# A change to a kernel

A Trainium2 kernel in Tile for eight cores. Each change is traced through the code before it is run; then its result is given, and at the end why.

## The kernel

This version passes the check below.

~~~python
import numpy as np
import ml_dtypes
from concourse import mybir
import concourse.bass as bass
from concourse.libnrt import PhysicalAddress
from concourse.replica_groups import get_dma_mask_from_physical, logical_to_physical_core_id
A = mybir.AluOpType
AF = mybir.ActivationFunctionType
AX = mybir.AxisListType
BF = mybir.dt.bfloat16
F16 = mybir.dt.float16
F32 = mybir.dt.float32
G8 = [list(range(8))]
BIG = 1.0e30
BIGK = 30000.0
N = 513
W = 128
LNSET = "natural_log_exp_and_others"
def input_shard_spec():
    return {"L0_attn_x": ("core_a", ("core_b", "hbm"), None)}
def _core_table():
    t = np.zeros((8, 128, 48), np.float32)
    for r in range(8):
        c = r % 4
        t[r, :, 44] = BIGK if c == 0 else 0.0
        t[r, :, 0] = 0.0 if c == 0 else 1.0
        for q in range(8):
            valid = (q // 4 == r // 4) and (q < r)
            t[r, :, 2 + q] = 0.0 if valid else BIG
            t[r, :, 10 + q] = -512.0 * (r - q) if valid else 0.0
            t[r, :, 18 + q] = 1.0 if valid else 0.0
            t[r, :, 26 + q] = 0.0 if valid else 1.0
            t[r, :, 34 + q] = 1.0 if q < r else 0.0
        if c:
            t[r, 2 * (r - 1), 42] = 1.0
            t[r, 2 * (r - 1) + 1, 43] = 1.0
    return t
def _mats():
    m = np.zeros((128, 5, 128), np.float32)
    m[:, 0] = np.eye(128)
    m[:, 1] = np.eye(128) - 1.0 / 128
    m[:, 2] = 1.0 / 128
    m[:, 3] = np.triu(np.ones((128, 128)), 1)
    m[:, 4] = 1.0
    return m.astype(ml_dtypes.bfloat16)
def _eye16():
    return np.stack([np.eye(128), np.ones((128, 128))], axis=1).astype(np.float16)
def _base():
    m = np.zeros((8, 64), np.float32)
    for e in range(8):
        m[:, e::8] = 512.0 * e - 2048.0
    return m.astype(ml_dtypes.bfloat16)
def _erows():
    m = np.zeros((8, 8, 128), np.float32)
    for e in range(8):
        m[e, e] = 1.0
    return m.astype(ml_dtypes.bfloat16)
VA = ["ln1_g", "ln1_b", "mix_k", "time_decay"]
VM = ["mix_v", "mix_r"]
VB = ["time_first", "ln2_g", "ln2_b", "cmix_k", "cmix_r"]
def kernel(tc, ins, outs):
    with tc.sbuf_pool(name="sb", bufs=1) as sb, tc.psum_pool(name="ps", bufs=1) as pp:
        _kernel(tc, ins, outs, sb, pp)
def _kernel(tc, ins, outs, sb, pp):
    nc = tc.nc
    V, S, P, T = nc.vector, nc.scalar, nc.gpsimd, nc.tensor
    out = outs[0]
    x0 = ins["L0_attn_x"][:, :, :].rearrange("b t c -> (b t) c")
    of = out[:, :, :].rearrange("b t c -> (b t) c")
    ctab_d = nc.inline_tensor(_core_table(), name="core_table")
    mats_d = nc.inline_tensor(_mats(), name="mats")
    eye16_d = nc.inline_tensor(_eye16(), name="eye16")
    erow_d = nc.inline_tensor(_erows(), name="erow")
    base_d = nc.inline_tensor(_base(), name="base")
    L = lambda n: ins["L0_attn_" + n]
    Fi = lambda n: ins["L0_ffn_" + n]
    def vecrow(n):
        s = L(n)
        return s[:, :, :].rearrange("a b c -> (a b) c") if len(s.shape) == 3 else s[:].rearrange("(a c) -> a c", a=1)
    def st(name, cols, dt=F32, parts=128):
        return sb.tile([parts] + (cols if isinstance(cols, list) else [cols]), dt, name=name)
    def pt(name, cols, bank, dt=F32):
        return pp.tile([128] + (cols if isinstance(cols, list) else [cols]), dt, name=name, offset=bank * 2048)
    HA, HB = (0, 257), (257, N)
    HALVES = (HA, HB)
    ex0 = st("ex0", 128, BF, parts=16)
    ex1 = st("ex1", [8, 2]); ex2 = st("ex2", [8, 2]); ex3 = st("ex3", [8, 8])
    every = [st(f"every{i}", [8, 256], BF) for i in range(2)]
    E = mybir.EngineType
    with tc.manual_schedule(engines={E.PE, E.Activation, E.DVE, E.Pool, E.SP}), \
            tc.collective(replica_groups=G8, shared_outs=[ex0[:], ex1[:], ex2[:], ex3[:], every[0][:], every[1][:]], sems=6) as cc:
        sem0, sem1, sem2, sem3, sem4, sem5 = cc.sems
        xl = st("xl", 128, BF, parts=2); x = st("x", [4, 128], BF); mats = st("mats", [5, 128], BF)
        va_ = st("va_", 128, BF, parts=8); vm_ = st("vm_", 128, BF, parts=8); vb_ = st("vb_", 128, BF, parts=8); wk = st("wk", [3, 128], BF)
        ident, cent, onesm, ltri, ones = (mats[:, i, :] for i in range(5))
        wz = st("wz", 512, BF)
        V.memset(va_[:], 0.0); V.memset(wz[:], 0.0); V.memset(vm_[:], 0.0); V.memset(vb_[:], 0.0)
        S.dma_start(out=xl[:], in_=x0[510:512, :])
        nc.sync.dma_start(out=x[:], in_=x0.rearrange("(p j) c -> p j c", j=4))
        S.dma_start(out=mats[:], in_=mats_d[:, :, :])
        for i, n in enumerate(VA):
            nc.sync.dma_start(out=va_[i:i + 1, :], in_=vecrow(n))
        S.dma_start(out=wk[:, 0, :], in_=L("w_tk")[:, :])
        S.preload_act_table_set(LNSET)
        ct = st("ct", 48)
        pid = P.partition_id()
        P.dma_start(out=ct[:], in_=ctab_d[bass.ds(pid, 1), :, :].rearrange("o p k -> p (o k)"))
        inc = cc.remote_dma_broadcast_einops(ex0[:], xl[:], remote_sem=sem0, repeat="R p f -> S (R p) f")
        cc.wait_inc(sem0, inc, acquire=[ex0[:]])
        ld = nc.sync.dma_start
        for i, n in enumerate(VM):
            ld(out=vm_[i:i + 1, :], in_=vecrow(n))
        ld(out=wk[:, 1, :], in_=L("w_tv")[:, :])
        ld(out=wk[:, 2, :], in_=L("w_tr")[:, :])
        for i, n in enumerate(VB):
            ld(out=vb_[i:i + 1, :], in_=vecrow(n))
        wg = st("wg", 8, BF); ld(out=wg[:], in_=Fi("wg")[:, :])
        wcr = st("wcr", 128, BF); ld(out=wcr[:], in_=L("w_cr")[:, :])
        wck = st("wck", 512, BF); ld(out=wck[:], in_=L("w_ck")[:, :])
        wcv = st("wcv", [4, 128], BF); ld(out=wcv[:], in_=L("w_cv")[:, :].rearrange("(p f) c -> p f c", f=4))
        base = st("base", 32, BF); P.memset(base[:], 0.0); ld(out=base[0:1, :], in_=base_d[0:1, 0:32])
        eye16 = st("eye16", [2, 128], F16); ld(out=eye16[:], in_=eye16_d[:, :, :])
        erow = st("erow", [8, 128], BF); P.memset(erow[:], 0.0); ld(out=erow[0:8, :, :], in_=erow_d[:, :, :])
        b1r = st("b1r", 512, BF); P.memset(b1r[:], 0.0); ld(out=b1r[0:8, :], in_=Fi("b1")[:, :])
        b2b = st("b2b", [8, 128], BF); ld(out=b2b[:], in_=Fi("b2")[:, :].rearrange("(o e) m -> o e m", o=1).broadcast_to([128, 8, 128]))
        w1 = st("w1", [8, 512], BF); w2 = st("w2", [8, 4, 128], BF)
        def load_experts(e):
            ld(out=w1[:, e:e + 4, :], in_=Fi("w1")[e:e + 4, :, :].rearrange("e m f -> m e f"))
            ld(out=w2[:, e:e + 4, :, :], in_=Fi("w2")[e:e + 4, :, :].rearrange("e (p f) m -> p e f m", f=4))
        wu = pt("wu", 512, 7)
        def warm(ap, n=1):
            for _ in range(n):
                T.matmul(wu[:, 0:ap.shape[1]], wz[:, 0:128], ap, start=True, stop=True)
        warm(wz[:], 9)
        epsc = st("epsc", 1); V.memset(epsc[:], 1e-5)
        c40 = st("c40", 1); V.memset(c40[:], 40.0)
        ms = st("ms", N); V.memset(ms[:, 0:1], BIGK)
        Pt = st("Pt", N, BF); V.memset(Pt[:, 0:1], 0.0)
        Aa = st("Aa", N, BF); V.memset(Aa[:, 0:1], 0.0)
        Cp = st("Cp", N, BF); V.memset(Cp[:, 0:1], 1.0)
        bs = st("bs", [5, 6]); mv = st("mv", [5, 2])
        V.memset(mv[:, 4, :], 0.0)
        for j in range(4):
            V.bn_stats(bs[:, j, :], x[:, j, :])
        for j in range(4):
            V.bn_aggr(mv[:, j, :], bs[:, j, :])
        V.bn_stats(bs[0:16, 4, :], ex0[:])
        V.bn_aggr(mv[0:16, 4, :], bs[0:16, 4, :])
        rs = st("rs", 5); nm = st("nm", 5)
        S.activation(rs[:], mv[:, :, 1], AF.Ln, bias=epsc[:])
        S.activation(rs[:], rs[:], AF.Exp, scale=-0.5)
        V.scalar_tensor_tensor(nm[:], mv[:, :, 0], -1.0, rs[:], op0=A.mult, op1=A.mult)
        xn = st("xn", [4, 128], BF); xnh = st("xnh", 128, BF, parts=16)
        for j in (0, 1):
            V.tensor_scalar(xn[:, j, :], x[:, j, :], rs[:, j:j + 1], nm[:, j:j + 1], op0=A.mult, op1=A.add)
        S.activation(xn[:, 2, :], x[:, 2, :], AF.Identity, bias=nm[:, 2:3], scale=rs[:, 2:3])
        P.tensor_scalar(xn[:, 3, :], x[:, 3, :], rs[:, 3:4], nm[:, 3:4], op0=A.mult, op1=A.add)
        pxt = pt("pxt", 512, 3, BF)
        for j in range(4):
            T.transpose(pxt[:, j * 128:(j + 1) * 128], x[:, j, :], ident)
        xT = st("xT", N, BF)
        ramp = st("ramp", N)
        P.iota(ramp[:], [[1, N]], base=0, channel_multiplier=0, allow_small_or_imprecise_dtypes=True)
        pva = pt("pva", 24, 2, BF)
        T.transpose(pva[:, 0:8], va_[:], ident[0:8, 0:8])
        vt = st("vt", 8); om = st("om", 3); vn = st("vn", 2); ctb = st("ctb", 3, BF); gm = st("gm", 2)
        V.tensor_copy(vt[:], pva[:, 0:8])
        V.tensor_scalar(om[:, 0:1], vt[:, 2:3], -1.0, 1.0, op0=A.mult, op1=A.add)
        col = {n: vt[:, i:i + 1] for i, n in enumerate(VA)}
        ph = [pt(f"ph{i}", [2, 128], i, BF) for i in range(2)]
        for j in range(4):
            T.transpose(ph[j // 2][:, j % 2, :], xn[:, j, :], ident)
        wmix = st("wmix", [8, 128], BF)
        def premix(eng, i, m, o):
            sg_, op = (-1.0, A.mult) if i == 0 else (None, A.bypass)
            eng.tensor_scalar(wmix[:, 2 * i, :], wk[:, i, :], m, sg_, op0=A.mult, op1=op)
            eng.tensor_scalar(wmix[:, 2 * i + 1, :], wk[:, i, :], o, sg_, op0=A.mult, op1=op)
        premix(V, 0, vt[:, 2:3], om[:, 0:1])
        V.tensor_scalar(xnh[:], ex0[:], rs[0:16, 4:5], nm[0:16, 4:5], op0=A.mult, op1=A.add)
        V.tensor_copy(ctb[:], ct[:, 42:45])
        V.tensor_scalar(gm[:], vt[:, 0:2], ct[:, 0:1], None, op0=A.mult)
        hT = st("hT", 514, BF)
        hv = hT[:, 2:514].rearrange("c (p j) -> c p j", j=4)
        V.tensor_scalar(hv[:, :, 0:2], ph[0][:].rearrange("c j p -> c p j"), col["ln1_g"], col["ln1_b"], op0=A.mult, op1=A.add)
        S.activation(hv[:, :, 2:4], ph[1][:].rearrange("c j p -> c p j"), AF.Identity, bias=col["ln1_b"], scale=col["ln1_g"])
        hal = pt("hal", 8, 4)
        T.matmul(hal[:, 0:2], xnh[:], ctb[0:16, 0:2], start=True, stop=True)
        T.matmul(hal[:, 2:4], ex0[:], ctb[0:16, 0:2], start=True, stop=True)
        V.tensor_scalar(hT[:, 0:2], hal[:, 0:2], gm[:, 0:1], gm[:, 1:2], op0=A.mult, op1=A.add)
        def proj(i, name, bank):
            ps = pt(name, 1024, bank)
            for lo, hi in ((0, 512), (512, 513)):
                T.matmul(ps[:, lo:hi], wmix[:, 2 * i, :], hT[:, lo + 1:hi + 1], start=True, stop=False)
                T.matmul(ps[:, lo:hi], wmix[:, 2 * i + 1, :], hT[:, lo:hi], start=False, stop=(i > 0 or lo > 0))
                if i == 0 and lo == 0:
                    T.matmul(ps[:, 0:1], ident, ctb[:, 2:3], start=False, stop=True)
            return ps
        T.transpose(pva[:, 16:24], vm_[:], ident[0:8, 0:8])
        kp = proj(0, "kp", 5)
        wramp = st("wramp", N); noff = st("noff", 8)
        V.tensor_scalar(wramp[:], ramp[:], col["time_decay"], None, op0=A.mult)
        V.tensor_scalar(noff[:], ct[:, 10:18], col["time_decay"], None, op0=A.mult)
        V.tensor_tensor(noff[:], noff[:], ct[:, 2:10], op=A.add)
        V.tensor_copy(vn[:], pva[:, 16:18])
        V.tensor_scalar(om[:, 1:3], vn[:], -1.0, 1.0, op0=A.mult, op1=A.add)
        premix(P, 2, vn[:, 1:2], om[:, 2:3])
        premix(V, 1, vn[:, 0:1], om[:, 1:2])
        S.activation(xT[:, 1:513].rearrange("c (p j) -> c p j", j=4), pxt[:].rearrange("c (j p) -> c p j", j=4), AF.Copy)
        V.tensor_copy(xT[:, 0:1], hal[:, 3:4])
        vp = proj(1, "vp", 0)
        rp = proj(2, "rp", 3)
        T.transpose(pva[:, 8:16], vb_[:], ident[0:8, 0:8])
        s1 = st("s1", 2); kwn = st("kwn", N)
        V.tensor_tensor_reduce(kwn[:, 0:512], kp[:, 0:512], wramp[:, 0:512], 1.0, BIG, A.add, A.min, accum_out=s1[:, 0:1])
        V.tensor_tensor(kwn[:, 512:513], kp[:, 512:513], wramp[:, 512:513], op=A.add)
        junk = st("junk", 512, BF)
        S.activation(junk[:], kwn[:, 0:512], AF.Exp, bias=s1[:, 0:1], scale=-1.0, accum_out=s1[:, 1:2])
        inc = cc.remote_dma_broadcast_einops(ex1[:], s1[:], remote_sem=sem1, repeat="R p f -> S p R f")
        cc.wait_inc(sem1, inc, acquire=[ex1[:]])
        d = st("d", N, F16); dp = st("dp", N, F16); dc = st("dc", N, F16)
        Ed = st("Ed", N, BF); bb = st("bb", N, BF); a_ = st("a_", N, BF); X = st("X", N, BF)
        wdec = col["time_decay"]
        def scan_ms(lo, hi):
            hi = min(hi, 512)
            V.tensor_tensor_scan(ms[:, lo + 1:hi + 1], kp[:, lo:hi], wdec.broadcast_to([128, hi - lo]),
                                 BIGK if lo == 0 else ms[:, lo:lo + 1], op0=A.min, op1=A.subtract)
        def diff(lo, hi):
            V.tensor_tensor(d[:, lo:hi], kp[:, lo:hi], ms[:, lo:hi], op=A.subtract)
            V.tensor_scalar(dp[:, lo:hi], d[:, lo:hi], 0.0, None, op0=A.max)
            V.tensor_scalar(dc[:, lo:hi], d[:, lo:hi], 40.0, None, op0=A.min)
            S.activation(bb[:, lo:hi], dp[:, lo:hi], AF.Exp, scale=-1.0)
            S.activation(Ed[:, lo:hi], dc[:, lo:hi], AF.Exp)
        def scan_pt(lo, hi):
            h2_ = min(hi, 512)
            V.tensor_scalar(a_[:, lo:hi], Ed[:, lo:hi], 1.0, None, op0=A.min)
            V.tensor_tensor_scan(Pt[:, lo + 1:h2_ + 1], a_[:, lo:h2_], bb[:, lo:h2_], 0.0 if lo == 0 else Pt[:, lo:lo + 1], op0=A.mult, op1=A.add)
        r_t = st("r_t", N); r = st("r", N, BF); vv = st("vv", N, BF)
        e1 = st("e1", 8); nmin = st("nmin", 1); e2 = st("e2", 8); pin = st("pin", 1); lin = st("lin", 1); e2s = st("e2s", 8)
        vu = st("vu", 8); eu = st("eu", 1)
        wgp = pt("wgp", 16, 2)
        wgf = st("wgf", 8); rl_ = st("rl_", [3, 16], BF)
        X1 = st("X1", N, BF); e1u = st("e1u", N, BF); t1 = st("t1", N, BF); e2v = st("e2v", N, BF)
        lx = st("lx", N); e2u = st("e2u", N, BF); lg = st("lg", N); g = st("g", N, BF)
        kwc = st("kwc", N); Ein = st("Ein", N, BF)
        CL = 1.0e18
        s2 = st("s2", 2)
        def scan_cp(lo, hi):
            hi = min(hi, 512)
            V.tensor_tensor_scan(Cp[:, lo + 1:hi + 1], e1u[:, lo:hi], e1u[:, lo:hi], 1.0 if lo == 0 else Cp[:, lo:lo + 1], op0=A.mult, op1=A.bypass)
        def scan_aa(lo, hi):
            hi = min(hi, 512)
            V.tensor_tensor(e2v[:, lo:hi], e2u[:, lo:hi], vv[:, lo:hi], op=A.mult)
            V.tensor_tensor_scan(Aa[:, lo + 1:hi + 1], e1u[:, lo:hi], e2v[:, lo:hi], 0.0 if lo == 0 else Aa[:, lo:lo + 1], op0=A.mult, op1=A.add)
        def make_x(lo, hi):
            V.tensor_tensor(X[:, lo:hi], Ein[:, lo:hi], X[:, lo:hi], op=A.add)
            V.tensor_scalar(X1[:, lo:hi], X[:, lo:hi], 1.0, CL, op0=A.max, op1=A.min)
            S.activation(lx[:, lo:hi], X1[:, lo:hi], AF.Ln)
            S.activation(e2u[:, lo:hi], lx[:, lo:hi], AF.Exp, scale=-1.0)
            V.tensor_scalar(e1u[:, lo:hi], X[:, lo:hi], 1.0, None, op0=A.min)
        def mul_x(lo, hi):
            V.tensor_tensor(X[:, lo:hi], Ed[:, lo:hi], Pt[:, lo:hi], op=A.mult)
        S.activation(vv[:], vp[:, 0:N], AF.Copy)
        scan_ms(*HA)
        T.matmul(wgp[:, 0:8], cent, wg[:], start=True, stop=True)
        diff(*HA)
        V.tensor_copy(vu[:], pva[:, 8:16])
        for i, n in enumerate(VB):
            col[n] = vu[:, i:i + 1]
        V.tensor_scalar(eu[:], col["time_first"], 80.0, -80.0, op0=A.min, op1=A.max)
        S.activation(eu[:], eu[:], AF.Exp, scale=-1.0)
        S.activation(r_t[:], rp[:, 0:N], AF.Relu, bias=c40[:])
        warm(bb[:, 0:257], 3)
        scan_ms(*HB)
        V.tensor_tensor(e1[:], ex1[:, :, 0], noff[:], op=A.add)
        V.tensor_tensor(d[:, HB[0]:N], kp[:, HB[0]:N], ms[:, HB[0]:N], op=A.subtract)
        V.tensor_reduce(nmin[:], e1[:], axis=AX.X, op=A.min)
        S.activation(e2[:], e1[:], AF.Exp, bias=nmin[:], scale=-1.0)
        V.memset(w1[0:1, 0, 0:1], 0.0)
        load_experts(0)
        load_experts(4)
        V.tensor_scalar(dp[:, HB[0]:N], d[:, HB[0]:N], 0.0, None, op0=A.max)
        V.tensor_scalar(dc[:, HB[0]:N], d[:, HB[0]:N], 40.0, None, op0=A.min)
        S.activation(bb[:, HB[0]:N], dp[:, HB[0]:N], AF.Exp, scale=-1.0)
        V.tensor_tensor_reduce(e2s[:], e2[:], ex1[:, :, 1], 1.0, 0.0, A.mult, A.add, accum_out=pin[:])
        S.activation(lin[:], pin[:], AF.Ln)
        S.activation(Ed[:, HB[0]:N], dc[:, HB[0]:N], AF.Exp)
        S.activation(wgf[:], wgp[:, 0:8], AF.Copy)
        warm(Ed[:, 0:257], 3); warm(bb[:, 257:N], 3)
        mg = st("mg", 4)
        P.tensor_tensor(mg[:, 0:1], col["cmix_r"], col["ln2_g"], op=A.mult)
        P.tensor_tensor(mg[:, 1:2], col["ln2_g"], mg[:, 0:1], op=A.subtract)
        P.tensor_tensor(mg[:, 2:3], col["cmix_k"], col["ln2_g"], op=A.mult)
        P.tensor_tensor(mg[:, 3:4], col["ln2_g"], mg[:, 2:3], op=A.subtract)
        bc = st("bc", [3], F32); bcb = st("bcb", 4, BF); nf = st("nf", 1)
        P.tensor_scalar(nf[:], ct[:, 0:1], -1.0, None, op0=A.add)
        P.tensor_scalar(bc[:, 0:1], col["cmix_k"], -1.0, 1.0, op0=A.mult, op1=A.add)
        P.tensor_scalar(bc[:, 1:2], col["cmix_r"], -1.0, 1.0, op0=A.mult, op1=A.add)
        P.tensor_scalar(bc[:, 0:2], bc[:, 0:2], col["ln2_b"], nf[:], op0=A.mult, op1=A.mult)
        P.tensor_copy(bcb[:, 0:1], col["ln2_b"])
        P.tensor_copy(bcb[:, 1:3], bc[:, 0:2])
        wcm = st("wcm", [2, 512], BF)
        for f in range(4):
            T.matmul(wgp[:, 8 + f:9 + f], wck[:, f::4], bcb[:, 0:1], start=True, stop=True)
        T.matmul(wgp[:, 12:13], wcr[:], bcb[:, 0:1], start=True, stop=True)
        fb = st("fb", 5); crb = st("crb", 1)
        P.tensor_scalar(wcm[:, 0, :], wck[:], mg[:, 2:3], None, op0=A.mult)
        P.tensor_scalar(wcm[:, 1, :], wck[:], mg[:, 3:4], None, op0=A.mult)
        P.tensor_scalar(wmix[:, 6, :], wcr[:], mg[:, 0:1], None, op0=A.mult)
        P.tensor_scalar(wmix[:, 7, :], wcr[:], mg[:, 1:2], None, op0=A.mult)
        P.tensor_copy(rl_[:, 0, 0:8], wgf[:])
        P.tensor_tensor(rl_[:, 0, 8:16], wgf[:], rl_[:, 0, 0:8], op=A.subtract)
        P.tensor_scalar(rl_[:, 1, :], rl_[:, 0, :], 2.0, None, op0=A.mult)
        cent2 = st("cent2", 128, BF)
        P.tensor_scalar(cent2[:], cent, 2.0, None, op0=A.mult)
        V.tensor_scalar(a_[:, 0:257], Ed[:, 0:257], 1.0, None, op0=A.min)
        V.scalar_tensor_tensor(lin[:], nmin[:], 40.0, lin[:], op0=A.add, op1=A.subtract)
        V.tensor_tensor_scan(Pt[:, 1:258], a_[:, 0:257], bb[:, 0:257], 0.0, op0=A.mult, op1=A.add)
        for lo, hi in HALVES:
            S.activation(kwc[:, lo:hi], kwn[:, lo:hi], AF.Relu, bias=lin[:], scale=-1.0)
            S.activation(Ein[:, lo:hi], kwc[:, lo:hi], AF.Exp, bias=c40[:], scale=-1.0)
        warm(Ed[:, 257:N], 4); warm(Ein[:, 0:257], 4); warm(vv[:, 0:512], 2)
        mul_x(*HA)
        scan_pt(*HB)
        make_x(*HA)
        mul_x(*HB)
        make_x(*HB)
        S.activation(r_t[:], r_t[:], AF.Exp, bias=c40[:], scale=-1.0)
        S.activation(r_t[:], r_t[:], AF.Ln, bias=1.0)
        warm(e1u[:, 0:257], 4); warm(e2u[:, 0:257], 4)
        scan_cp(*HA)
        scan_aa(*HA)
        V.tensor_scalar(t1[:], X[:], eu[:], CL, op0=A.mult, op1=A.min)
        S.activation(lg[:], t1[:], AF.Ln, bias=1.0)
        S.activation(g[:], lg[:], AF.Exp, scale=-1.0)
        S.activation(r[:], r_t[:], AF.Exp, scale=-1.0)
        scan_cp(*HB)
        scan_aa(*HB)
        V.tensor_copy(s2[:, 0:1], Cp[:, 512:513])
        warm(e2u[:, 257:N], 4); warm(e2v[:, 257:512], 5)
        V.tensor_copy(s2[:, 1:2], Aa[:, 512:513])
        warm(Aa[:, 0:512], 3)
        inc = cc.remote_dma_broadcast_einops(ex2[:], s2[:], remote_sem=sem2, repeat="R p f -> S p R f")
        cc.wait_inc(sem2, inc, acquire=[ex2[:]])
        rg = st("rg", N, BF); hg = st("hg", N, BF); rgv = st("rgv", N, BF); hA = st("hA", N, BF); hC = st("hC", N, BF)
        V.tensor_tensor(rg[:], r[:], g[:], op=A.mult)
        V.tensor_tensor(hg[:], r[:], rg[:], op=A.subtract)
        V.tensor_tensor(hA[:], hg[:], Aa[:, 0:N], op=A.mult)
        P.tensor_tensor(rgv[:], rg[:], vv[:], op=A.mult)
        A8 = st("A8", 8); B8 = st("B8", 8); sc8 = st("sc8", 8)
        V.tensor_tensor(A8[:], ex2[:, :, 0], ct[:, 18:26], op=A.mult)
        V.tensor_tensor(B8[:], ex2[:, :, 1], ct[:, 18:26], op=A.mult)
        V.tensor_tensor(A8[:], A8[:], ct[:, 26:34], op=A.add)
        V.tensor_tensor_scan(sc8[:], A8[:], B8[:], 0.0, op0=A.mult, op1=A.add)
        centa = st("centa", 128, BF)
        V.tensor_scalar(centa[:], cent, sc8[:, 7:8], None, op0=A.mult)
        for lo, hi in HALVES:
            V.tensor_tensor(hC[:, lo:hi], hg[:, lo:hi], Cp[:, lo:hi], op=A.mult)
        V.tensor_copy(fb[:], wgp[:, 8:13])
        V.tensor_scalar(crb[:], fb[:, 4:5], 40.0, None, op0=A.add)
        P.tensor_scalar(rl_[:, 2, :], rl_[:, 0, :], sc8[:, 7:8], None, op0=A.mult)
        zt = pt("zt", [4, 128], 3); zl = pt("zl", [4, 8], 4)
        ckv = st("ckv", 512, BF)
        zterms = [(xT, cent2[:], 1, 1), (rgv, cent, 0, 1), (hA, cent, 0, 1), (hC, centa[:], 2, 1), (ckv, cent, 0, 0)]
        def zmm(i):
            t, m, w, o = zterms[i]
            for j in range(4):
                lh = t[:, o + j:o + 512:4]
                T.matmul(zl[:, j, :], lh, rl_[:, w, 0:8], start=(i == 0 and j == 0), stop=False)
                T.matmul(zl[:, j, :], lh, rl_[:, w, 8:16], start=False, stop=(i == 4 and j == 3))
                if i < 4:
                    T.matmul(zt[:, j, :], lh, m, start=(i == 0 and j == 0), stop=False)
            if i == 4:
                for j in range(4):
                    T.matmul(zt[:, j, :], t[:, o + j:o + 512:4], m, start=False, stop=(j == 3))
        zmm(0)
        xc = [pt(f"xc{i}", 512, 5 + i) for i in range(2)]
        terms = [(cent, xT), (cent, hA), (cent, rgv), (centa[:], hC)]
        for i, (m, t) in enumerate(terms):
            for q, (lo, hi) in enumerate(HALVES):
                T.matmul(xc[q][:, 0:hi - lo], m, t[:, lo:hi], start=(i == 0), stop=(i == 3))
        vr = [pt(f"vr{i}", 512, i) for i in range(2)]
        sq = st("sq", N, BF); r2 = st("r2", N); h2 = st("h2", N, BF)
        for q, (lo, hi) in enumerate(HALVES):
            S.activation(sq[:, lo:hi], xc[q][:, 0:hi - lo], AF.Square)
            T.matmul(vr[q][:, 0:hi - lo], onesm, sq[:, lo:hi], start=True, stop=True)
        zmm(1); zmm(2); zmm(3)
        warm(sq[:, 0:512], 2)
        for q, (lo, hi) in enumerate(HALVES):
            S.activation(r2[:, lo:hi], vr[q][:, 0:hi - lo], AF.Ln, bias=epsc[:])
            S.activation(r2[:, lo:hi], r2[:, lo:hi], AF.Exp, scale=-0.5)
            V.tensor_tensor(h2[:, lo:hi], xc[q][:, 0:hi - lo], r2[:, lo:hi], op=A.mult)
        kk = [st(f"kk{q}", [4, 256], BF) for q in range(2)]
        rl = [st(f"rl{q}", [4, 256], BF) for q in range(2)]
        ckb = ((2, 0), (7, 5))
        ck = [[pt(f"ck{q}{i}", [2, 256], ckb[q][i]) for i in range(2)] for q in range(2)]
        crp = pt("crp", [2, 256], 1)
        kvp = pt("kvp", [2, 256], 6)
        cr = st("cr", 512, BF); crt = st("crt", 512)
        def ckmm(q, f):
            c = ck[q][f // 2][:, f % 2, :]
            lo = 256 * q
            first, last = f % 2 == 0, f % 2 == 1
            T.matmul(c, wcm[:, 0, f::4], h2[:, lo + 1:lo + 257], start=first, stop=False)
            T.matmul(c, wcm[:, 1, f::4], h2[:, lo:lo + 256], start=False, stop=(q == 1 and last))
            if q == 0:
                T.matmul(c[:, 0:1], wck[:, f::4], bcb[:, 1:2], start=False, stop=last)
        def crmm(q):
            lo = 256 * q
            T.matmul(crp[:, q, :], wmix[:, 6, :], h2[:, lo + 1:lo + 257], start=True, stop=False)
            T.matmul(crp[:, q, :], wmix[:, 7, :], h2[:, lo:lo + 256], start=False, stop=(q == 1))
            if q == 0:
                T.matmul(crp[:, 0, 0:1], wcr[:], bcb[:, 2:3], start=False, stop=True)
        for q in range(2):
            sl = slice(256 * q, 256 * q + 256)
            crmm(q)
            for f in range(4):
                ckmm(q, f)
            V.tensor_scalar(crt[:, sl], crp[:, q, :], fb[:, 4:5], -40.0, op0=A.add, op1=A.max)
            for f in (0, 1):
                S.activation(rl[q][:, f, :], ck[q][0][:, f, :], AF.Relu, bias=fb[:, f:f + 1])
            for f in (2, 3):
                V.tensor_scalar(rl[q][:, f, :], ck[q][1][:, f - 2, :], fb[:, f:f + 1], 0.0, op0=A.add, op1=A.max)
            S.activation(crt[:, sl], crt[:, sl], AF.Exp, scale=-1.0)
            S.activation(crt[:, sl], crt[:, sl], AF.Ln, bias=1.0)
            S.activation(cr[:, sl], crt[:, sl], AF.Exp, scale=-1.0)
            if q == 0:
                P.tensor_tensor(kk[q][:, 0:2, :], rl[q][:, 0:2, :], rl[q][:, 0:2, :], op=A.mult)
            else:
                V.tensor_tensor(kk[q][:, 0:2, :], rl[q][:, 0:2, :], rl[q][:, 0:2, :], op=A.mult)
            V.tensor_tensor(kk[q][:, 2:4, :], rl[q][:, 2:4, :], rl[q][:, 2:4, :], op=A.mult)
        wu2 = pt("wu2", 512, 0)
        def warm2(ap, n=1):
            for _ in range(n):
                T.matmul(wu2[:, 0:ap.shape[1]], wz[:, 0:128], ap, start=True, stop=True)
        warm2(rl[1][:, 0:2, :].rearrange("p f c -> p (f c)"), 2)
        for q in range(2):
            for f in range(4):
                T.matmul(kvp[:, q, :], wcv[:, f, :], kk[q][:, f, :], start=(f == 0), stop=(f == 3))
            if q == 0:
                warm2(rl[1][:, 2:4, :].rearrange("p f c -> p (f c)"), 2)
        warm2(kk[1][:, 2:4, :].rearrange("p f c -> p (f c)"), 3)
        for q in range(2):
            V.tensor_tensor(ckv[:, 256 * q:256 * q + 256], cr[:, 256 * q:256 * q + 256], kvp[:, q, :], op=A.mult)
        zmm(4)
        warm2(ckv[:, 0:512], 4)
        zb = st("zb", [4, 128], BF); zs = st("zs", 128); va4 = st("va4", 4); rs4 = st("rs4", 4)
        for j in range(4):
            S.activation(zs[:], zt[:, j, :], AF.Square, accum_out=va4[:, j:j + 1])
        S.activation(rs4[:], va4[:], AF.Ln, bias=epsc[:], scale=1.0 / 128)
        S.activation(rs4[:], rs4[:], AF.Exp, scale=-0.5)
        for j in range(4):
            S.activation(zb[:, j, :], zt[:, j, :], AF.Copy, scale=rs4[:, j:j + 1])
        mx = st("mx", 4); sh = st("sh", [4, 8]); oh0 = st("oh0", [4, 8]); oh = st("oh", [4, 8], BF); rev = st("rev", [4, 8]); mx2 = st("mx2", 4)
        bc8 = lambda t: t[:].unsqueeze(2).broadcast_to([128, 4, 8])
        P.iota(rev[:], [[0, 4], [-1, 8]], base=8, channel_multiplier=0, allow_small_or_imprecise_dtypes=True)
        iof = st("iof", [8, 128], F16)
        P.iota(iof[:], [[512, 8], [1, 128]], base=-2048, channel_multiplier=0, allow_small_or_imprecise_dtypes=True)
        iop = st("iop", 8)
        P.iota(iop[:], [[512, 8]], base=-2048, channel_multiplier=1, allow_small_or_imprecise_dtypes=True)
        iob = st("iob", 8)
        P.iota(iob[:], [[512, 8]], base=-2048, channel_multiplier=0, allow_small_or_imprecise_dtypes=True)
        V.tensor_reduce(mx[:], zl[:], axis=AX.X, op=A.max)
        V.tensor_tensor(oh0[:], zl[:], bc8(mx), op=A.is_ge)
        V.tensor_tensor(oh0[:], oh0[:], rev[:], op=A.mult)
        V.tensor_reduce(mx2[:], oh0[:], axis=AX.X, op=A.max)
        V.tensor_tensor(oh[:], rev[:], bc8(mx2), op=A.is_equal)
        V.tensor_tensor(sh[:], zl[:], bc8(mx), op=A.subtract)
        cnp = pt("cnp", [5, 8], 7)
        warm2(ckv[:, 0:512], 1)
        T.matmul(cnp[:, 0:4, :], ones, base[:], start=True, stop=False)
        for j in range(4):
            T.matmul(cnp[:, 0:4, :], ltri, oh[:, j:j + 1, :].broadcast_to([128, 4, 8]), start=False, stop=False)
        for j in range(3):
            T.matmul(cnp[:, j + 1:4, :], ident, oh[:, j:j + 1, :].broadcast_to([128, 3 - j, 8]), start=False, stop=False)
        for j in range(4):
            T.matmul(cnp[:, 4, :], ones, oh[:, j, :], start=False, stop=(j == 3))
        warm2(oh[:].rearrange("p j e -> p (j e)"), 1)
        warm2(ckv[:, 0:512], 2)
        pm = st("pm", [4, 8]); slot = st("slot", 4); cnt = st("cnt", 8)
        V.tensor_tensor(pm[:], cnp[:, 0:4, :], oh[:], op=A.mult)
        V.tensor_reduce(slot[:], pm[:], axis=AX.X, op=A.add)
        dg = st("dg", [4, 128], F16); srow = st("srow", 512, F16)
        for j in range(4):
            P.tensor_scalar(dg[:, j, :], eye16[:, 0, :], slot[:, j:j + 1], None, op0=A.mult)
        Pm = st("Pm", [4, 8, 128], BF); xs = st("xs", [8, 128], BF)
        xsp = [pt(f"xsp{i}", [2, 128], b) for i, b in enumerate((1, 5, 6, 0))]
        def onehot(lo, hi):
            for j in range(4):
                V.tensor_scalar(Pm[:, j, lo:hi, :], iof[:, lo:hi, :], slot[:, j:j + 1], None, op0=A.is_equal)
        def gather(i):
            for j in range(4):
                T.matmul(xsp[i][:], zb[:, j, :], Pm[:, j, 2 * i:2 * i + 2, :], start=(j == 0), stop=(j == 3))
        eg = st("eg", [4, 8]); sg = st("sg", 4); gate = st("gate", 4)
        V.tensor_tensor(sh[:], sh[:], bc8(rs4), op=A.mult)
        onehot(0, 2)
        V.tensor_copy(cnt[:], cnp[:, 4, :])
        gather(0)
        S.activation(eg[:], sh[:], AF.Exp)
        S.preload_act_table_set("gelu_apprx_tanh_and_others")
        onehot(2, 4)
        V.tensor_copy(xs[:, 0:2, :], xsp[0][:])
        gather(1)
        onehot(4, 8)
        V.tensor_copy(xs[:, 2:4, :], xsp[1][:])
        inc = cc.remote_dma_broadcast_einops(ex3[:], cnt[:], remote_sem=sem3, repeat="R p f -> S p R f")
        cc.wait_inc(sem3, inc, acquire=[ex3[:]])
        srp = pt("srp", 512, 2)
        acc = pt("acc", [4, 128], 2)
        PmT = st("PmT", [8, 512], BF)
        x4 = st("x4", [4, 128])
        ys = st("ys", [8, 128], BF); h = st("h", [8, 4, 128], BF)
        hp = [pt(f"hp{e}", [4, 128], (4, 7, 1)[e % 3]) for e in range(8)]
        yp = [pt(f"yp{e}", 128, (5, 6, 0)[e % 3]) for e in range(8)]
        def up(e):
            for f in range(4):
                T.matmul(hp[e][:, f, :], b1r[:, f::4], erow[:, e, :], start=(f == 0), stop=False)
            for f in range(4):
                T.matmul(hp[e][:, f, :], w1[:, e, f::4], xs[:, e, :], start=False, stop=(f == 3))
            S.activation(h[:, e], hp[e][:], AF.Gelu_apprx_tanh)
        def down(e):
            for f in range(4):
                T.matmul(yp[e][:], h[:, e, f, :], w2[:, e, f, :], start=(f == 0), stop=(f == 3))
            V.tensor_tensor(ys[:, e, :], yp[e][:], b2b[:, e, :], op=A.add)
        def comb(e):
            for j in range(4):
                T.matmul(acc[:, j, :], PmT[:, e, j * 128:(j + 1) * 128], ys[:, e, :], start=(e == 0 and j == 0), stop=(e == 7 and j == 3))
        def pmt(e):
            V.tensor_scalar(PmT[:, e, :], srow[:], iop[:, e:e + 1], None, op0=A.is_equal)
        up(0)
        T.matmul(srp[:], eye16[:, 1, :], dg[:].rearrange("p j t -> p (j t)"), start=True, stop=True)
        gather(2)
        S.activation(xs[:, 4:6, :], xsp[2][:], AF.Copy)
        S.activation(srow[:], srp[:], AF.Copy)
        up(1)
        gather(3)
        S.activation(xs[:, 6:8, :], xsp[3][:], AF.Copy)
        up(2)
        down(0)
        pmt(0); pmt(1)
        up(3)
        down(1)
        pmt(2)
        for j in range(2):
            S.activation(x4[:, j, :], zt[:, j, :], AF.Copy, scale=rs4[:, j:j + 1])
        comb(0)
        up(4)
        down(2)
        pmt(3)
        comb(1)
        up(5)
        for j in range(2, 4):
            S.activation(x4[:, j, :], zt[:, j, :], AF.Copy, scale=rs4[:, j:j + 1])
        down(3)
        pmt(4)
        comb(2)
        up(6)
        down(4)
        pmt(5); pmt(6); pmt(7)
        comb(3)
        up(7)
        down(5)
        pmr = st("pmr", [8, 8]); pre = st("pre", 8); gk = st("gk", 4)
        V.tensor_reduce(sg[:], eg[:], axis=AX.X, op=A.add)
        V.reciprocal(gate[:], sg[:])
        top = st("top", 1, mybir.dt.int32, parts=1)
        V.tensor_reduce(top[:], cnt[0:1, :], axis=AX.X, op=A.max)
        V.tensor_tensor(pmr[:], ex3[:], ct[:, 34:42].unsqueeze(2).broadcast_to([128, 8, 8]), op=A.mult)
        V.tensor_reduce(pre[:], pmr[:].rearrange("p r e -> p e r"), axis=AX.X, op=A.add)
        V.tensor_tensor(pre[:], pre[:], iob[:], op=A.subtract)
        V.tensor_tensor(pm[:], oh[:], pre[:].unsqueeze(1).broadcast_to([128, 4, 8]), op=A.mult)
        comb(4)
        down(6)
        V.tensor_reduce(gk[:], pm[:], axis=AX.X, op=A.add)
        V.tensor_tensor(gk[:], gk[:], slot[:], op=A.add)
        V.tensor_scalar(gk[:], gk[:], 512.0, None, op0=A.is_lt)
        V.tensor_tensor(gk[:], gk[:], gate[:], op=A.mult)
        comb(5)
        down(7)
        comb(6)
        comb(7)
        novf = nc.values_load(top[0:1, 0:1], engines=[E.PE, E.Activation, E.DVE], min_val=0, max_val=512)
        with tc.If(novf > W):
            bse = st("bse", 4); okm = st("okm", 4); mk = st("mk", [4, 8]); xo = st("xo", 512, BF); ho = st("ho", [4, 512], BF)
            V.tensor_tensor(pm[:], oh[:], iob[:].unsqueeze(1).broadcast_to([128, 4, 8]), op=A.mult)
            V.tensor_reduce(bse[:], pm[:], axis=AX.X, op=A.add)
            V.tensor_tensor(okm[:], slot[:], bse[:], op=A.subtract)
            V.scalar_tensor_tensor(okm[:], okm[:], float(W), gk[:], op0=A.is_ge, op1=A.mult)
            V.tensor_tensor(mk[:], oh[:], bc8(okm), op=A.mult)
            xop = pt("xop", 512, 4, BF)
            for j in range(4):
                T.transpose(xop[:, j * 128:(j + 1) * 128], zb[:, j, :], ident)
            V.tensor_copy(xo[:], xop[:])
            for e in range(8):
                for f in range(4):
                    ph2 = pt(f"ph2_{e}_{f}", 512, (7, 1)[f % 2])
                    T.matmul(ph2[:], w1[:, e, f::4], xo[:], start=True, stop=False)
                    T.matmul(ph2[:], b1r[:, f::4], erow[:, e, 0:1].broadcast_to([128, 512]), start=False, stop=True)
                    S.activation(ho[:, f, :], ph2[:], AF.Gelu_apprx_tanh)
                for j in range(4):
                    py2 = pt(f"py2_{e}_{j}", 128, (5, 6)[j % 2])
                    T.matmul(py2[:], onesm, b2b[:, e, :], start=True, stop=False)
                    for f in range(4):
                        T.matmul(py2[:], ho[:, f, j * 128:(j + 1) * 128], w2[:, e, f, :], start=False, stop=(f == 3))
                    V.scalar_tensor_tensor(x4[:, j, :], py2[:], mk[:, j, e:e + 1], x4[:, j, :], op0=A.mult, op1=A.add)
        S.preload_act_table_set(LNSET)
        o = st("o", [4, 128]); bs5 = st("bs5", [4, 6]); mv5 = st("mv5", [4, 2]); rs5 = st("rs5", 4); nm5 = st("nm5", 4)
        o5 = [st(f"o5{i}", [2, 128], BF) for i in range(2)]
        def stats(i):
            for j in (2 * i, 2 * i + 1):
                V.scalar_tensor_tensor(o[:, j, :], acc[:, j, :], gk[:, j:j + 1], x4[:, j, :], op0=A.mult, op1=A.add)
            for j in (2 * i, 2 * i + 1):
                V.bn_stats(bs5[:, j, :], o[:, j, :])
            for j in (2 * i, 2 * i + 1):
                V.bn_aggr(mv5[:, j, :], bs5[:, j, :])
            sl = slice(2 * i, 2 * i + 2)
            S.activation(rs5[:, sl], mv5[:, sl, 1], AF.Ln, bias=epsc[:])
            S.activation(rs5[:, sl], rs5[:, sl], AF.Exp, scale=-0.5)
        def shift(i):
            sl = slice(2 * i, 2 * i + 2)
            V.scalar_tensor_tensor(nm5[:, sl], mv5[:, sl, 0], -1.0, rs5[:, sl], op0=A.mult, op1=A.mult)
        def scaled(eng, j):
            dst = o5[j // 2][:, j % 2, :]
            if eng is S:
                S.activation(dst, o[:, j, :], AF.Identity, bias=nm5[:, j:j + 1], scale=rs5[:, j:j + 1])
            else:
                V.tensor_scalar(dst, o[:, j, :], rs5[:, j:j + 1], nm5[:, j:j + 1], op0=A.mult, op1=A.add)
        stats(0)
        for j in (2, 3):
            V.scalar_tensor_tensor(o[:, j, :], acc[:, j, :], gk[:, j:j + 1], x4[:, j, :], op0=A.mult, op1=A.add)
        shift(0)
        scaled(S, 0)
        for j in (2, 3):
            V.bn_stats(bs5[:, j, :], o[:, j, :])
        scaled(V, 1)
        for j in (2, 3):
            V.bn_aggr(mv5[:, j, :], bs5[:, j, :])
        S.activation(rs5[:, 2:4], mv5[:, 2:4, 1], AF.Ln, bias=epsc[:])
        S.activation(rs5[:, 2:4], rs5[:, 2:4], AF.Exp, scale=-0.5)
        shift(1)
        scaled(V, 2)
        scaled(S, 3)
        flat = lambda i: o5[i][:].rearrange("p j c -> p (j c)")
        ov_ = of.rearrange("(r p i j) c -> i p r (j c)", p=128, r=8, i=2)
        for arm in tc.SwitchCoreId([E.Pool, E.SP, E.Activation], n=128):
            me = arm.logical % 8
            to = PhysicalAddress.from_phys(logical_to_physical_core_id(arm.logical - me, 0))
            if me:
                for i, sem in ((0, sem4), (1, sem5)):
                    cc.remote_dma(every[i][:, me, :], flat(i), remote_sem=sem, pid=to.pnc, routing_id=to.rid,
                                  dma_engine_mask=get_dma_mask_from_physical(arm.pa.phys, to.phys))
            else:
                total = sum(bin(get_dma_mask_from_physical(logical_to_physical_core_id(arm.logical + r, 0), to.phys)).count("1") for r in range(1, 8))
                for i, eng, sem in ((0, nc.sync, sem4), (1, S, sem5)):
                    cc.wait_inc(sem, total, acquire=[every[i][:]])
                    eng.dma_start(out=ov_[i][:, 0, :], in_=flat(i))
                    eng.dma_start(out=ov_[i][:, 1:8, :], in_=every[i][:, 1:8, :])
~~~

## The check

Each version is built for the chip and then run in the instruction-level simulator with its race detector on. The run must end, and the outputs must be finite and agree with the reference within bounds. A version can fail by a data race, a semaphore race, a deadlock, NaN or inf, wrong values, a read of memory that it has not written, or a refusal by the build. The simulator fills memory that was never written with NaN and refuses most reads of bytes that still belong to an earlier tile. Tile gives a tile its slot at its first write; tiles of one tag take their slots in the order in which the code first writes them, while other ready work may be reordered; a deadlock over slots is found when the kernel is built.

## Change 1, to the kernel above

~~~diff
--- before.py
+++ after.py
@@ -13,6 +13,7 @@
 G8 = [list(range(8))]
 BIG = 1.0e30
 BIGK = 30000.0
+ALPHA = 0.5
 N = 513
 W = 128
 LNSET = "natural_log_exp_and_others"
@@ -53,7 +54,7 @@
 def _erows():
     m = np.zeros((8, 8, 128), np.float32)
     for e in range(8):
-        m[e, e] = 1.0
+        m[e, e] = 1.0 / (128.0 * ALPHA)
     return m.astype(ml_dtypes.bfloat16)
 VA = ["ln1_g", "ln1_b", "mix_k", "time_decay"]
 VM = ["mix_v", "mix_r"]
@@ -302,7 +303,7 @@
         for f in range(4):
             T.matmul(wgp[:, 8 + f:9 + f], wck[:, f::4], bcb[:, 0:1], start=True, stop=True)
         T.matmul(wgp[:, 12:13], wcr[:], bcb[:, 0:1], start=True, stop=True)
-        fb = st("fb", 5); crb = st("crb", 1)
+        fb = st("fb", 5)
         P.tensor_scalar(wcm[:, 0, :], wck[:], mg[:, 2:3], None, op0=A.mult)
         P.tensor_scalar(wcm[:, 1, :], wck[:], mg[:, 3:4], None, op0=A.mult)
         P.tensor_scalar(wmix[:, 6, :], wcr[:], mg[:, 0:1], None, op0=A.mult)
@@ -322,6 +323,7 @@
         mul_x(*HA)
         scan_pt(*HB)
         make_x(*HA)
+        S.activation(fb[:], wgp[:, 8:13], AF.Copy)
         mul_x(*HB)
         make_x(*HB)
         S.activation(r_t[:], r_t[:], AF.Exp, bias=c40[:], scale=-1.0)
@@ -336,9 +338,7 @@
         scan_cp(*HB)
         scan_aa(*HB)
         V.tensor_copy(s2[:, 0:1], Cp[:, 512:513])
-        warm(e2u[:, 257:N], 4); warm(e2v[:, 257:512], 5)
         V.tensor_copy(s2[:, 1:2], Aa[:, 512:513])
-        warm(Aa[:, 0:512], 3)
         inc = cc.remote_dma_broadcast_einops(ex2[:], s2[:], remote_sem=sem2, repeat="R p f -> S p R f")
         cc.wait_inc(sem2, inc, acquire=[ex2[:]])
         rg = st("rg", N, BF); hg = st("hg", N, BF); rgv = st("rgv", N, BF); hA = st("hA", N, BF); hC = st("hC", N, BF)
@@ -355,8 +355,6 @@
         V.tensor_scalar(centa[:], cent, sc8[:, 7:8], None, op0=A.mult)
         for lo, hi in HALVES:
             V.tensor_tensor(hC[:, lo:hi], hg[:, lo:hi], Cp[:, lo:hi], op=A.mult)
-        V.tensor_copy(fb[:], wgp[:, 8:13])
-        V.tensor_scalar(crb[:], fb[:, 4:5], 40.0, None, op0=A.add)
         P.tensor_scalar(rl_[:, 2, :], rl_[:, 0, :], sc8[:, 7:8], None, op0=A.mult)
         zt = pt("zt", [4, 128], 3); zl = pt("zl", [4, 8], 4)
         ckv = st("ckv", 512, BF)
@@ -373,18 +371,28 @@
                 for j in range(4):
                     T.matmul(zt[:, j, :], t[:, o + j:o + 512:4], m, start=False, stop=(j == 3))
         zmm(0)
+        w1c = st("w1c", [8, 512], BF)
+        def fold(e, eng, bank):
+            ps = pt(f"w1p{e}", 512, bank)
+            T.matmul(ps[:], cent, w1[:, e, :], start=True, stop=False)
+            T.matmul(ps[:], erow[:, e, :], b1r[:], start=False, stop=True)
+            return ps
+        folds = [fold(e, None, b) for e, b in enumerate((0, 1, 0, 1, 0, 7, 2, 1))]
+        for e in (0, 1, 2, 3, 4, 7):
+            S.activation(w1c[:, e, :], folds[e][:], AF.Copy)
         xc = [pt(f"xc{i}", 512, 5 + i) for i in range(2)]
         terms = [(cent, xT), (cent, hA), (cent, rgv), (centa[:], hC)]
         for i, (m, t) in enumerate(terms):
             for q, (lo, hi) in enumerate(HALVES):
                 T.matmul(xc[q][:, 0:hi - lo], m, t[:, lo:hi], start=(i == 0), stop=(i == 3))
+        for e in (5, 6):
+            V.tensor_copy(w1c[:, e, :], folds[e][:])
         vr = [pt(f"vr{i}", 512, i) for i in range(2)]
         sq = st("sq", N, BF); r2 = st("r2", N); h2 = st("h2", N, BF)
         for q, (lo, hi) in enumerate(HALVES):
             S.activation(sq[:, lo:hi], xc[q][:, 0:hi - lo], AF.Square)
             T.matmul(vr[q][:, 0:hi - lo], onesm, sq[:, lo:hi], start=True, stop=True)
         zmm(1); zmm(2); zmm(3)
-        warm(sq[:, 0:512], 2)
         for q, (lo, hi) in enumerate(HALVES):
             S.activation(r2[:, lo:hi], vr[q][:, 0:hi - lo], AF.Ln, bias=epsc[:])
             S.activation(r2[:, lo:hi], r2[:, lo:hi], AF.Exp, scale=-0.5)
@@ -482,14 +490,17 @@
         dg = st("dg", [4, 128], F16); srow = st("srow", 512, F16)
         for j in range(4):
             P.tensor_scalar(dg[:, j, :], eye16[:, 0, :], slot[:, j:j + 1], None, op0=A.mult)
-        Pm = st("Pm", [4, 8, 128], BF); xs = st("xs", [8, 128], BF)
-        xsp = [pt(f"xsp{i}", [2, 128], b) for i, b in enumerate((1, 5, 6, 0))]
+        Pm = st("Pm", [4, 9, 128], BF); xs = st("xs", [9, 128], BF)
+        xsp = [pt(f"xsp{i}", [2 + i // 3, 128], b) for i, b in enumerate((1, 5, 6, 0))]
         def onehot(lo, hi):
             for j in range(4):
-                V.tensor_scalar(Pm[:, j, lo:hi, :], iof[:, lo:hi, :], slot[:, j:j + 1], None, op0=A.is_equal)
+                V.tensor_scalar(Pm[:, j, lo:hi, :], iof[:, lo:hi, :] if lo < 8 else iof[:, 4:5, :], (slot if lo < 8 else slx)[:, j:j + 1], None, op0=A.is_equal)
         def gather(i):
             for j in range(4):
-                T.matmul(xsp[i][:], zb[:, j, :], Pm[:, j, 2 * i:2 * i + 2, :], start=(j == 0), stop=(j == 3))
+                T.matmul(xsp[i][:, 0:2, :], zb[:, j, :], Pm[:, j, 2 * i:2 * i + 2, :], start=(j == 0), stop=(j == 3))
+            if i == 3:
+                for j in range(4):
+                    T.matmul(xsp[i][:, 2, :], zb[:, j, :], Pm[:, j, 8, :], start=(j == 0), stop=(j == 3))
         eg = st("eg", [4, 8]); sg = st("sg", 4); gate = st("gate", 4)
         V.tensor_tensor(sh[:], sh[:], bc8(rs4), op=A.mult)
         onehot(0, 2)
@@ -498,42 +509,56 @@
         S.activation(eg[:], sh[:], AF.Exp)
         S.preload_act_table_set("gelu_apprx_tanh_and_others")
         onehot(2, 4)
-        V.tensor_copy(xs[:, 0:2, :], xsp[0][:])
+        V.tensor_scalar(xs[:, 0:2, :], xsp[0][:], ALPHA, None, op0=A.add)
         gather(1)
+        top = st("top", 1); hot = st("hot", 8); bas = st("bas", 1); slx = st("slx", 4); iopx = st("iopx", 1)
+        eix = st("eix", 1, mybir.dt.int32, parts=1); over = st("over", 1, mybir.dt.int32, parts=1); ovr = st("ovr", 8); ovs = st("ovs", 2)
+        w1x = st("w1x", 512, BF); w2x = st("w2x", [4, 128], BF); b2x = st("b2x", 128, BF)
+        V.tensor_reduce(top[:], cnt[:], axis=AX.X, op=A.max)
+        V.tensor_scalar(hot[:], cnt[:], top[:], None, op0=A.is_ge)
+        V.scalar_tensor_tensor(hot[:], iob[:], 4096.0, hot[:], op0=A.add, op1=A.mult)
+        V.tensor_reduce(bas[:], hot[:], axis=AX.X, op=A.max)
+        V.tensor_scalar(eix[:], bas[0:1, :], 1.0 / 512, -4.0, op0=A.mult, op1=A.add)
         onehot(4, 8)
-        V.tensor_copy(xs[:, 2:4, :], xsp[1][:])
+        V.tensor_scalar(bas[:], bas[:], 4096.0 - W, None, op0=A.subtract)
+        V.tensor_scalar(slx[:], slot[:], bas[:], None, op0=A.subtract)
+        onehot(8, 9)
+        V.tensor_scalar(iopx[:], iop[:, 4:5], bas[:], None, op0=A.add)
+        hix = P.value_load(eix[0:1, 0:1], min_val=0, max_val=7)
+        P.dma_start(out=w1x[:], in_=w1c[:, bass.ds(hix, 1), :].rearrange("p o f -> p (o f)"))
+        P.dma_start(out=w2x[:], in_=w2[:, bass.ds(hix, 1), :, :].rearrange("p o f m -> p (o f) m"))
+        P.dma_start(out=b2x[:], in_=b2b[:, bass.ds(hix, 1), :].rearrange("p o m -> p (o m)"))
+        V.tensor_scalar(xs[:, 2:4, :], xsp[1][:], ALPHA, None, op0=A.add)
         inc = cc.remote_dma_broadcast_einops(ex3[:], cnt[:], remote_sem=sem3, repeat="R p f -> S p R f")
         cc.wait_inc(sem3, inc, acquire=[ex3[:]])
         srp = pt("srp", 512, 2)
         acc = pt("acc", [4, 128], 2)
-        PmT = st("PmT", [8, 512], BF)
+        PmT = st("PmT", [9, 512], BF)
         x4 = st("x4", [4, 128])
-        ys = st("ys", [8, 128], BF); h = st("h", [8, 4, 128], BF)
-        hp = [pt(f"hp{e}", [4, 128], (4, 7, 1)[e % 3]) for e in range(8)]
-        yp = [pt(f"yp{e}", 128, (5, 6, 0)[e % 3]) for e in range(8)]
+        ys = st("ys", [9, 128], BF); h = st("h", [9, 4, 128], BF)
+        hp = [pt(f"hp{e}", [4, 128], (4, 7, 1)[e % 3]) for e in range(9)]
+        yp = [pt(f"yp{e}", 128, (5, 6, 0)[e % 3]) for e in range(9)]
         def up(e):
             for f in range(4):
-                T.matmul(hp[e][:, f, :], b1r[:, f::4], erow[:, e, :], start=(f == 0), stop=False)
-            for f in range(4):
-                T.matmul(hp[e][:, f, :], w1[:, e, f::4], xs[:, e, :], start=False, stop=(f == 3))
+                T.matmul(hp[e][:, f, :], (w1c[:, e, :] if e < 8 else w1x[:])[:, f::4], xs[:, e, :], start=(f == 0), stop=(f == 3))
             S.activation(h[:, e], hp[e][:], AF.Gelu_apprx_tanh)
         def down(e):
             for f in range(4):
-                T.matmul(yp[e][:], h[:, e, f, :], w2[:, e, f, :], start=(f == 0), stop=(f == 3))
-            V.tensor_tensor(ys[:, e, :], yp[e][:], b2b[:, e, :], op=A.add)
+                T.matmul(yp[e][:], h[:, e, f, :], w2[:, e, f, :] if e < 8 else w2x[:, f, :], start=(f == 0), stop=(f == 3))
+            V.tensor_tensor(ys[:, e, :], yp[e][:], b2b[:, e, :] if e < 8 else b2x[:], op=A.add)
         def comb(e):
             for j in range(4):
-                T.matmul(acc[:, j, :], PmT[:, e, j * 128:(j + 1) * 128], ys[:, e, :], start=(e == 0 and j == 0), stop=(e == 7 and j == 3))
+                T.matmul(acc[:, j, :], PmT[:, e, j * 128:(j + 1) * 128], ys[:, e, :], start=(e == 0 and j == 0), stop=(e == 8 and j == 3))
         def pmt(e):
-            V.tensor_scalar(PmT[:, e, :], srow[:], iop[:, e:e + 1], None, op0=A.is_equal)
+            V.tensor_scalar(PmT[:, e, :], srow[:], iop[:, e:e + 1] if e < 8 else iopx[:], None, op0=A.is_equal)
         up(0)
         T.matmul(srp[:], eye16[:, 1, :], dg[:].rearrange("p j t -> p (j t)"), start=True, stop=True)
         gather(2)
-        S.activation(xs[:, 4:6, :], xsp[2][:], AF.Copy)
+        S.activation(xs[:, 4:6, :], xsp[2][:], AF.Copy, bias=ALPHA)
         S.activation(srow[:], srp[:], AF.Copy)
         up(1)
         gather(3)
-        S.activation(xs[:, 6:8, :], xsp[3][:], AF.Copy)
+        S.activation(xs[:, 6:9, :], xsp[3][:], AF.Copy, bias=ALPHA)
         up(2)
         down(0)
         pmt(0); pmt(1)
@@ -555,46 +580,57 @@
         comb(2)
         up(6)
         down(4)
-        pmt(5); pmt(6); pmt(7)
+        pmt(5); pmt(6)
         comb(3)
         up(7)
         down(5)
+        pmt(7)
+        comb(4)
+        up(8)
+        down(6)
+        pmt(8)
+        comb(5)
         pmr = st("pmr", [8, 8]); pre = st("pre", 8); gk = st("gk", 4)
         V.tensor_reduce(sg[:], eg[:], axis=AX.X, op=A.add)
         V.reciprocal(gate[:], sg[:])
-        top = st("top", 1, mybir.dt.int32, parts=1)
-        V.tensor_reduce(top[:], cnt[0:1, :], axis=AX.X, op=A.max)
+        V.tensor_scalar(ovr[:], cnt[:], float(W), 0.0, op0=A.subtract, op1=A.max)
+        V.tensor_reduce(ovs[:, 0:1], ovr[:], axis=AX.X, op=A.add)
+        V.tensor_scalar(ovs[:, 1:2], top[:], float(W), 0.0, op0=A.subtract, op1=A.max)
+        V.tensor_scalar(ovs[:, 1:2], ovs[:, 1:2], 128.0, None, op0=A.min)
+        V.tensor_tensor(over[:], ovs[0:1, 0:1], ovs[0:1, 1:2], op=A.subtract)
         V.tensor_tensor(pmr[:], ex3[:], ct[:, 34:42].unsqueeze(2).broadcast_to([128, 8, 8]), op=A.mult)
         V.tensor_reduce(pre[:], pmr[:].rearrange("p r e -> p e r"), axis=AX.X, op=A.add)
         V.tensor_tensor(pre[:], pre[:], iob[:], op=A.subtract)
         V.tensor_tensor(pm[:], oh[:], pre[:].unsqueeze(1).broadcast_to([128, 4, 8]), op=A.mult)
-        comb(4)
-        down(6)
+        down(7)
         V.tensor_reduce(gk[:], pm[:], axis=AX.X, op=A.add)
         V.tensor_tensor(gk[:], gk[:], slot[:], op=A.add)
         V.tensor_scalar(gk[:], gk[:], 512.0, None, op0=A.is_lt)
         V.tensor_tensor(gk[:], gk[:], gate[:], op=A.mult)
-        comb(5)
-        down(7)
         comb(6)
+        down(8)
         comb(7)
-        novf = nc.values_load(top[0:1, 0:1], engines=[E.PE, E.Activation, E.DVE], min_val=0, max_val=512)
-        with tc.If(novf > W):
+        comb(8)
+        novf = nc.values_load(over[0:1, 0:1], engines=[E.PE, E.Activation, E.DVE], min_val=0, max_val=512)
+        with tc.If(novf > 0):
             bse = st("bse", 4); okm = st("okm", 4); mk = st("mk", [4, 8]); xo = st("xo", 512, BF); ho = st("ho", [4, 512], BF)
             V.tensor_tensor(pm[:], oh[:], iob[:].unsqueeze(1).broadcast_to([128, 4, 8]), op=A.mult)
             V.tensor_reduce(bse[:], pm[:], axis=AX.X, op=A.add)
             V.tensor_tensor(okm[:], slot[:], bse[:], op=A.subtract)
             V.scalar_tensor_tensor(okm[:], okm[:], float(W), gk[:], op0=A.is_ge, op1=A.mult)
+            V.tensor_scalar(bse[:], slx[:], 0.0, None, op0=A.is_ge)
+            V.scalar_tensor_tensor(bse[:], slx[:], 128.0, bse[:], op0=A.is_lt, op1=A.mult)
+            V.tensor_tensor(bse[:], bse[:], okm[:], op=A.mult)
+            V.tensor_tensor(okm[:], okm[:], bse[:], op=A.subtract)
             V.tensor_tensor(mk[:], oh[:], bc8(okm), op=A.mult)
             xop = pt("xop", 512, 4, BF)
             for j in range(4):
                 T.transpose(xop[:, j * 128:(j + 1) * 128], zb[:, j, :], ident)
-            V.tensor_copy(xo[:], xop[:])
+            V.tensor_scalar(xo[:], xop[:], ALPHA, None, op0=A.add)
             for e in range(8):
                 for f in range(4):
                     ph2 = pt(f"ph2_{e}_{f}", 512, (7, 1)[f % 2])
-                    T.matmul(ph2[:], w1[:, e, f::4], xo[:], start=True, stop=False)
-                    T.matmul(ph2[:], b1r[:, f::4], erow[:, e, 0:1].broadcast_to([128, 512]), start=False, stop=True)
+                    T.matmul(ph2[:], w1c[:, e, f::4], xo[:], start=True, stop=True)
                     S.activation(ho[:, f, :], ph2[:], AF.Gelu_apprx_tanh)
                 for j in range(4):
                     py2 = pt(f"py2_{e}_{j}", 128, (5, 6)[j % 2])
~~~

### Trace

1. Hunks in order.
 - ALPHA = 0.5 is added; `erow` holds 1/64 instead of 1.
 - `crb` goes; `fb` is now copied from `wgp` (bank 2) by ACT, earlier.
 - Three `warm` lines into `wu` (bank 7) go, and later `warm(sq...)`.
 - `w1c` [8,512] is built from eight PSUM tiles `w1p0..7` in banks 0,1,0,1,0,7,2,1, drained by ACT (0,1,2,3,4,7) and DVE (5,6).
 - `Pm`, `xs`, `PmT`, `ys`, `h`, `hp`, `yp` grow to 9; `xsp[3]` becomes [3,128].
 - New hot-expert chain: `top`, `hot`, `bas`, `eix`, `slx`, `iopx`, a Pool register `hix`, three Pool DMAs.
 - `up` loses its bias matmuls; `comb`/`pmt`/`down` get a ninth trip; the If tests `over`, and its body masks tokens already served.

2. Algebra of the folded bias. `fold` computes cent·w1[e] plus `erow[:, e, :]`ᵀ·`b1r`. `cent` is symmetric, and only row e of `erow` is nonzero, so the second term is b1[e,f]/64 on each of the 128 rows. `up` then multiplies by xs = z + 0.5. The terms are z·cent·w1 = z·w1 for centred z; 0.5 times the column sums of cent·w1, which are 0; sum(z)·b1/64, near 0; and 0.5·128/64·b1 = b1. Is z centred? All `zterms` use `cent`, `cent2` or `centa`, and 127/128 is exact in bf16, so yes. The additional bf16 rounding of xs and w1c is the size of the existing bf16 rounding. All four `xs` evacuations add ALPHA: DVE adds for pairs 0 and 1, ACT `Copy` with `bias=ALPHA` for 2 and 3. The Trainium skill gives ACTIVATE as func(scale·in + bias), so ACT adds it too. The fallback's `xo` also adds it, and its bias matmul is gone.

3. PSUM slots of the folds. On PE: f0→bank 0, f1→1, f2→0, f3→1, f4→0, f5→7, f6→2, f7→1. Banks 0 and 1 belonged to `vp`, whose only read is `S.activation(vv[:], ...)`, long before. Question: f2 is written in the text before w1p0 is read; does that lock? f2 waits on ACT copy 0, which needs only f0. f3 waits copy 1, f4 copy 2, f7 copy 3. ACT order 0,1,2,3,4,7 needs f4 only after copy 3 and f7 only after copy 4, so the waits advance. The same text order exists already: the `wgp[:, 0:8]` matmul in bank 2 precedes `V.tensor_copy(vu[:], pva[:, 8:16])`, with `pva` at the same offset, so engine orders rather than text order govern. No cycle.

4. Bank 7 and bank 2. w1p5 needs `wu` finished: the remaining `warm` calls all precede the folds on PE, and `warm(sq...)` after them is removed. Had it stayed, `wu` would have been accessed after its slot passed on. w1p6 needs `wgp` finished: its readers are `wgf` and the new `S.activation(fb[:], wgp[:, 8:13], AF.Copy)`, both ahead. That copy needs the five small matmuls, which need `bcb` from Pool, which needs `vu` and `ct`; no ACT work after it feeds them. DVE reads folds 5 and 6 after hC; `ck` takes banks 2 and 7 later. `vr` takes 0 and 1 after copies 4 and 7, which precede `sq` on ACT.

5. `xsp[3]` is 3·128·4 = 1536 bytes, inside a bank. The second group's start=True clears bits over the bank; the Trainium skill says it clears bits, not data, and columns 0:2 are already complete. `xs[:, 6:9, :]` therefore reads written, valid data.

6. The index chain. `cnt` equals the counts on every partition, since `ones` sums oh. `hot` is (512e − 2048 + 4096) for the largest; the maximum gives bas = 512e + 2048, the highest e on a tie. eix = bas/512 − 4 = e: 0 for e=0, 3 for e=3, 7 for e=7, exact. Then bas − (4096 − 128) = 512e − 1920. slx for a hot token of rank k is k − 128, so 128..255 hit `iof[:, 4:5, :]`, which runs 0..127. A neighbour e+1 gives at least 384, and e−1 at most −129: no false hit. `iopx` = p + 512e − 1920 matches `srow` for those ranks, exact in fp16 below 2048. `slx` is bound before `onehot(8, 9)`, and the conditional does not evaluate it for lo < 8.

7. Dynamic copies. `hix` is loaded after `eix`; `w1c[:, bass.ds(hix, 1), :]` reads a tile whose eight rows were all written well before by ACT and DVE. Shapes: [128,512], [128,4,128], [128,128], matching. The destinations are written once and then read by `up(8)` and `down(8)`. The dynamic step is along the free dimension, not the partition, and dtypes match, so nothing casts. Does Pool's wait block DVE? DVE writes `eix` without needing Pool's later work.

8. Ninth trip banks: hp8 in bank 1 follows hp5, yp8 in bank 0 follows yp5; both predecessors are consumed by h5 and ys5. `pmt(4)` precedes comb(4), pmt(5) comb(5), pmt(7) comb(7), pmt(8) comb(8). The closing flag moves to e == 8. When no rank reaches 128, PmT[8] is all zero and ys[8] is finite, so it adds nothing.

9. Overflow. `over` = Σmax(cnt−128,0) − min(max(top−128,0),128). With counts 200 and 150: 94 − 72 = 22, the If runs. With a single 200: 72 − 72 = 0, skipped. In the If, bse is 1 for slx in 0..127 and is removed from okm; `bse` is overwritten only after its read in okm. Range 0..512 holds. Tokens are thus counted once.

10. Space. Growth is about 8 KiB for w1c, 2¼ KiB for w1x, w2x and b2x, and under 5 KiB in the ninth slots; listed large tiles stay far under 208 KiB. `crb` has no reader, and no use of the old int32 `top` remains.

11. Weighing: no fault found. The riskiest access is the reuse of bank 0 by w1p2 before w1p0's read appears in the text; ACT's copy order, with copy 0 depending on f0 alone, closes it. The residual doubt is the builder's handling of the register-indexed SBUF copy. The forecast is a pass.

Verdict before the run: it passes the check (chance of passing: 80 in 100).

### Result

The version passed the check.

## Why change 1 passed

A near version deadlocked:

~~~text
concourse.bass_interp.DeadlockException: Deadlock detected!
Tile w1p5_499 (needed by I-500, InstMatmult from kernel.py::377) is waiting for a slot of tag 'offset=14336 bytes=2048 bufs=1 align_bytes=32' of pool 'ps' (bufs=1); all of that tag's slots are held by wu_170.
If the tiles on a line above must be live at the same time, raise bufs= for their tag or give some of them another tag.
If tiles on the same bytes must be live at the same time, give one of them other bytes, for example with offset= or a larger ring window.
Core 0, ins I-501, InstMatmult from kernel.py::378 deadlocked waiting for instruction I-500, InstMatmult from kernel.py::377 to start in instruction I-501
[cut]
~~~

From that version to this one:

~~~diff
--- before.py
+++ after.py
@@ -394,5 +394,4 @@
             T.matmul(vr[q][:, 0:hi - lo], onesm, sq[:, lo:hi], start=True, stop=True)
         zmm(1); zmm(2); zmm(3)
-        warm(sq[:, 0:512], 2)
         for q, (lo, hi) in enumerate(HALVES):
             S.activation(r2[:, lo:hi], vr[q][:, 0:hi - lo], AF.Ln, bias=epsc[:])
~~~

Bank 7 is where this could most easily have broken. `wu` is one tile there, `wu = pt("wu", 512, 7)`, and the new `folds` line puts `w1p5` on the same bytes. The message shows the tag as single-slot (`bufs=1`). The rule, as the message states it: a tile needing a slot of that tag waits while another tile holds it. That `wu` gives it up only after its last use is inferred from the near pair.

The near version still had `warm(sq[:, 0:512], 2)` after the folds. That line writes `wu` through `T.matmul`, so PE would reach it only behind the fold of expert 5, while that fold waited for `wu` to finish. The message names the wait and the holder: `w1p5_499`, needed by I-500, waits for a slot held by `wu_170`, and I-501 waits for I-500 to start. The only line that differs is that `warm`.

In the passing version the last uses of `wu` are `warm(e1u[:, 0:257], 4); warm(e2u[:, 0:257], 4)`, ahead of every fold on PE. Later warm-up goes through `wu2` in bank 0. The other reused banks also free in time: `vp` is read only into `vv`, and the new ACT copy into `fb` finishes `wgp` before the folds.

On a chip. No chip run of this version is shown, and a pass in the simulator leaves that open.

The trace in hindsight. Step 4 decided it: the remaining `warm` calls precede the folds and `warm(sq...)` is gone.

Step 4 is false in "would have been accessed after its slot passed on": the slot never passes, since `w1p5` waits for it and the build deadlocks. Step 1 is false in "Three `warm` lines": two lines holding three calls go there. Step 2's "so yes" is too strong: `centa` is `cent` times `sc8` stored in bf16, so z is centred only up to rounding. Step 11 names bank 0 under `w1p2` as riskiest; the near run shows bank 7 under `w1p5`.

The pass settles the doubt over the builder's handling of the register-indexed SBUF copy. Whether any expert passed 128 tokens on a core, so that the copied values reached the output, is not shown.

To carry over. When a new tile is placed by offset on a single-slot PSUM bank, find the old tile's last use in the whole kernel, helper calls included. Check that this last use does not itself wait, through an engine's order or through data, for the new tile's first write.
